# A change to a kernel

A Trainium2 kernel in raw Bass. Each change is traced through the code before it is run; then its result is given, and at the end why.

## The inputs

The reference program's inputs, by name, type and shape:

~~~text
x: float32 [2500, 256]
src: int32 [82500]
dst: int32 [82500]
edge_attr_256: float32 [82500, 256]
L0_gnn_We1: float32 [256, 512]
L0_gnn_be1: float32 [512]
L0_gnn_We2: float32 [512, 256]
L0_gnn_be2: float32 [256]
L0_gnn_Wn1: float32 [256, 512]
L0_gnn_bn1: float32 [512]
L0_gnn_Wn2: float32 [512, 256]
L0_gnn_bn2: float32 [256]
L0_gnn_eps: float32 [1]
~~~

## The kernel

This version passes the check below. Parts that the changes do not touch are left out, as marked.

~~~python
from contextlib import ExitStack
import concourse.bass as bass
from concourse import mybir
ALU = mybir.AluOpType
ACT = mybir.ActivationFunctionType
AX = mybir.AxisListType
F32 = mybir.dt.float32
F32R = mybir.dt.float32r
I32 = mybir.dt.int32
P = 128
NODES = 2500
EDGES = 82500
F = 256
HID = 512
EB = 512
J = EB // P
Q = 32
S = EB // Q
KF = F // P
KH = HID // P
BLOCKS = -(-EDGES // EB)
OVERLAP = BLOCKS * EB - EDGES
WIN = -(-NODES // P)
TAILN = NODES - (WIN - 1) * P
GROUPS = WIN // J
LOOP = (BLOCKS - 4) // 2
LN_EPS = 1e-5
FAR = 8192.0
def gnn_program(nc, x, src, dst, edge, We1, be1, We2, be2, Wn1, bn1, Wn2, bn2, eps, out):
    assert WIN % J == 0 and BLOCKS % 2 == 0 and BLOCKS > P and EB == 4 * P
    ctx = ExitStack()
    with ctx:
        def sb(name, shape, dt=F32):
            return ctx.enter_context(nc.sbuf_tensor(name, shape, dt))
        def bank(name, shape):
            return ctx.enter_context(nc.psum_tensor(name, shape, F32))
        def sem(name):
            return ctx.enter_context(nc.semaphore(name))
        htab = nc.dram_tensor("h_rows", (WIN * P, F), F32, kind="Internal").ap()
        wtab = nc.dram_tensor("windows", (2 * P, 2), I32, kind="Internal").ap()
        h_sb = sb("h_sb", [P, WIN, F])
        acc = sb("acc", [P, WIN, F])
        w1 = {k: [sb(f"w1{k}_{p}", [P, KF, HID], F32R) for p in ("hi", "lo")] for k in ("e", "n")}
        w2 = {k: [sb(f"w2{k}_{p}", [P, KH, F], F32R) for p in ("hi", "lo")] for k in ("e", "n")}
        b1 = {k: sb(f"b1{k}", [P, KH]) for k in ("e", "n")}
        b2 = {k: sb(f"b2{k}", [P, F]) for k in ("e", "n")}
        ep1 = sb("ep1", [P, 1])
# ... lines 48 to 54 left out
        hg = [sb(f"hg{i}", [P, J, F]) for i in range(2)]
# ... lines 56 to 58 left out
        sel = [sb(f"sel{i}", [P, J, P], F32R) for i in range(2)]
        sel_x = sb("sel_x", [P, J, P], F32R)
        node_id = sb("node_id", [P, WIN * P])
        part_id = sb("part_id", [P, 1])
        ident = sb("ident", [P, P])
        dst_i, src_i, dst_f, src_f, dst_far = (
            h_sb[:, 4 * n:4 * n + 4, :].rearrange("p t f -> p (t f)").rearrange("p (c e) -> p c e", c=2)
            for n in range(5))
        dst_i, src_i = dst_i.bitcast(I32), src_i.bitcast(I32)
        lim_f = sb("lim_f", [P, 2, 2])
        lim_i = sb("lim_i", [P, 2, 2], I32)
        win_i = sb("win_i", [P, 2, 2], I32)
        win_n = sb("win_n", [P, 2, 2], I32)
        win_row = sb("win_row", [1, 2 * BLOCKS], I32)
        dst_col = sb("dst_col", [P, BLOCKS, J])
        src_col = sb("src_col", [P, BLOCKS, J], I32)
        idx_now = [sb(f"idx_now{i}", [P, J], I32) for i in range(2)]
        stats = sb("stats", [P, WIN, 6])
        mv = sb("mv", [P, WIN, 2])
# ... lines 78 to 85 left out
        psH = [bank(f"psH{i}", [P, EB]) for i in range(3)]
        psM = [bank(f"psM{q}", [P, 2, F]) for q in range(2)]
        psA = bank("psA", [P, EB])
        H_BANK = [0, 1, 2, 0]
        x_in = [sem(f"x_in{g}") for g in range(GROUPS)]
        src_in = sem("src_in")
        dst_in = sem("dst_in")
# ... lines 93 to 97 left out
        wtab_out = sem("wtab_out")
        wrow_in = sem("wrow_in")
# ... lines 100 to 106 left out
        dst_float = sem("dst_float")
        src_T = sem("src_T")
        dst_T = sem("dst_T")
        src_cols = sem("src_cols")
        dst_cols = sem("dst_cols")
        win_done = sem("win_done")
        ln_var = sem("ln_var")
        ln_sqrt = sem("ln_sqrt")
        ln_z = sem("ln_z")
        acc_relu = sem("acc_relu")
        acc_init = sem("acc_init")
        h_done = sem("h_done")
        eps_done = sem("eps_done")
        whi_done = sem("whi_done")
        wlo_done = sem("wlo_done")
# ... lines 122 to 134 left out
        sel_done = sem("sel_done")
        agg_done = sem("agg_done")
        added = sem("added")
        selx_done = sem("selx_done")
# ... lines 139 to 145 left out
        def staged(t, k):
            return t[:, :, :].rearrange("p a b -> p (a b)").rearrange("p (k h) -> p k h", k=k)
        def rows(t):
            return t.rearrange("(t p) f -> p t f", p=P)
        W1_IN, W2_IN, WN1_IN, WN2_IN = w_in
        FULLN = (WIN - 1) * P
        @block.sync
        def _(sp):
            sp.wait_ge(pads_done, 3)
            last = BLOCKS - 1 - P
            sp.dma_start(src_i[:, 0, :], src[0:P * EB].rearrange("(s e) -> s e", e=EB)).then_inc(src_in, 16)
            sp.dma_start(src_i[0:last, 1, :],
                         src[P * EB:(BLOCKS - 1) * EB].rearrange("(s e) -> s e", e=EB)).then_inc(src_in, 16)
            sp.dma_start(src_i[last:last + 1, 1, :],
                         src[EDGES - EB:EDGES].rearrange("(o e) -> o e", o=1)).then_inc(src_in, 16)
            for g in range(GROUPS):
                full = min((g + 1) * EB, FULLN)
                sp.dma_start(acc[:, g * J:full // P, :], rows(x[g * EB:full, :])).then_inc(x_in[g], 16)
            sp.dma_start(acc[0:TAILN, WIN - 1, :], x[FULLN:NODES, :]).then_inc(x_in[GROUPS - 1], 16)
            def load(par, start):
                for q in range(P // Q):
                    sp.dma_start(e_in[par][q * Q:(q + 1) * Q, :, :],
                                 edge[bass.ds(start, EB), 2 * Q * q:2 * Q * (q + 1)].rearrange(
                                     "(s g) f -> s g f", g=S)).then_inc(e_loaded[par], 16)
            load(0, 0)
            load(1, EB)
            sp.dma_start(dst_i[:, 0, :], dst[0:P * EB].rearrange("(s e) -> s e", e=EB)).then_inc(dst_in, 16)
            sp.dma_start(dst_i[0:last, 1, :],
                         dst[P * EB:(BLOCKS - 1) * EB].rearrange("(s e) -> s e", e=EB)).then_inc(dst_in, 16)
            sp.dma_start(dst_i[last:last + 1, 1, OVERLAP:EB],
                         dst[(BLOCKS - 1) * EB:EDGES].rearrange("(o e) -> o e", o=1)).then_inc(dst_in, 16)
            for g in range(GROUPS):
                sp.wait_ge(h_done, g + 1)
                sp.dma_start(rows(htab[g * EB:(g + 1) * EB, :]), h_sb[:, g * J:(g + 1) * J, :]
                             ).then_inc(htab_out, 16)
            sp.wait_ge(win_done, 2)
            sp.dma_start(wtab.rearrange("(c p) w -> p c w", p=P), win_n[:, :, :]).then_inc(wtab_out, 16)
            sp.wait_ge(wtab_out, 16)
            sp.dma_start(win_row[:, :], wtab[0:BLOCKS, :].rearrange("(o b) w -> o (b w)", o=1)).then_inc(wrow_in, 16)
            with sp.Fori(0, (BLOCKS - 4) // 2) as i:
                for par in range(2):
                    sp.wait_ge(tr_done, 2 * i + par + 1)
# ... lines 188 to 192 left out
            def x_again(g):
                if g < 2:
                    sp.wait_ge(pre_done, 2 * (BLOCKS - 2 + g) + 2)
                if (g + 1) * J < WIN:
                    sp.dma_start(hg[g % 2][:, :, :], rows(x[g * EB:(g + 1) * EB, :])).then_inc(x_back[g % 2], 16)
                else:
                    sp.dma_start(hg[g % 2][:, 0:J - 1, :], rows(x[g * EB:FULLN, :])).then_inc(x_back[g % 2], 16)
                    sp.dma_start(hg[g % 2][0:TAILN, J - 1, :], x[FULLN:NODES, :]).then_inc(x_back[g % 2], 16)
            x_again(0)
            x_again(1)
            for g in range(GROUPS):
                for q in range(2):
                    t0 = g * J + 2 * q
                    sp.wait_ge(pre_done, 2 * (BLOCKS + g) + q + 1)
                    if t0 + 2 < WIN:
                        sp.dma_start(rows(out[t0 * P:(t0 + 2) * P, :]), pre[q][:, :, :]).then_inc(out_done[q], 16)
                    else:
                        sp.dma_start(out[t0 * P:(t0 + 1) * P, :], pre[q][:, 0, :]).then_inc(out_done[q], 16)
                        sp.dma_start(out[(t0 + 1) * P:NODES, :], pre[q][0:TAILN, 1, :]).then_inc(out_done[q], 16)
                if g + 2 < GROUPS:
                    x_again(g + 2)
            sp.wait_ge(out_done[0], 16 * GROUPS)
            sp.wait_ge(out_done[1], 16 * (GROUPS + 1))
        @block.gpsimd
        def _(pool):
            nc.gpsimd.iota(part_id[:, :], [[0, 1]], base=0, channel_multiplier=1,
                           allow_small_or_imprecise_dtypes=True).then_inc(iota_done, 1)
            nc.gpsimd.iota(node_id[:, 0:P], [[1, P]], base=0, channel_multiplier=0,
                           allow_small_or_imprecise_dtypes=True).then_inc(iota_done, 1)
            nc.gpsimd.iota(node_id[:, P:WIN * P], [[1, (WIN - 1) * P]], base=P, channel_multiplier=0,
                           allow_small_or_imprecise_dtypes=True).then_inc(iota_wide, 1)
            def gather(b, rnd, par, wait=True):
                if wait:
                    pool.wait_ge(pre_done, 2 * b - 2)
# ... lines 227 to 234 left out
                        in_offset=bass.IndirectOffsetOnAxis(ap=idx_now[par][:, j:j + 1], axis=0),
                    ).then_inc(gathered[par], 16)
            pool.wait_ge(small_in, 80)
            for g in range(GROUPS):
                pool.wait_ge(acc_relu, g + 1)
                nc.gpsimd.tensor_tensor(
                    h_sb[:, g * J:(g + 1) * J, :], acc[:, g * J:(g + 1) * J, :],
                    b2["e"][:, :].rearrange("p (o f) -> p o f", o=1).to_broadcast([P, J, F]),
                    ALU.add).then_inc(h_done, 1)
            pool.wait_ge(src_cols, 2)
            pool.wait_ge(wlo_done, 2)
            pool.wait_ge(htab_out, 16 * GROUPS)
            gather(0, 0, 0, wait=False)
            gather(1, 0, 1, wait=False)
# ... lines 249 to 252 left out
        def _(pe):
            pe.wait_ge(ident_done, 1)
            def index_T(tab, banks, ready, done):
                pe.wait_ge(ready, 1)
                for c in range(2):
                    for j in range(J):
                        last = nc.tensor.transpose(
                            banks[c][:, j * P:(j + 1) * P], tab[:, c, j * P:(j + 1) * P], ident[:, :])
                    last.then_inc(done, 1)
            def T(g):
                for k in range(KF):
                    if g > 0:
                        pe.wait_ge(nlo_done, 2 * g + k - 1)
                    for j in range(J):
                        last = nc.tensor.transpose(psT[k][:, j * P:(j + 1) * P],
                                                   acc[:, g * J + j, k * P:(k + 1) * P], ident[:, :])
                    last.then_inc(t_done, 1)
            def M1(b, par, kind, first=False):
                hi, lo = w1[kind]
                if kind == "e":
                    pe.wait_ge(elo_done, b + 1)
                else:
                    pe.wait_ge(nlo_done, 2 * (b - BLOCKS) + 2)
                for m in range(KH):
                    if m == 3:
                        pe.wait_ge(hfull_done, 4 * b + 1)
                    elif not first:
                        pe.wait_ge(hfull_done, 4 * b if m == 0 else 4 * b - 3 + m)
                    ps = psH[H_BANK[m]][:, :]
                    c = slice(m * P, (m + 1) * P)
                    for k in range(KF):
                        nc.tensor.matmul(ps, hi[:, k, c], eT_hi[par][:, k, :], start=(k == 0), stop=False)
                        nc.tensor.matmul(ps, hi[:, k, c], eT_lo[par][:, k, :], start=False, stop=False)
                        last = nc.tensor.matmul(ps, lo[:, k, c], eT_hi[par][:, k, :],
                                                start=False, stop=(k == KF - 1))
                    last.then_inc(m1_done, 1)
            def M2(b, par, kind, first=False):
                hi, lo = w2[kind]
                pe.wait_ge(hlo_done, 4 * b + 4)
                for j in range(J):
                    if j % 2 == 0 and not first:
                        pe.wait_ge(pre_done, 2 * b - 1 + j // 2)
                    ps = psM[j // 2][:, j % 2, :]
                    c = slice(j * P, (j + 1) * P)
                    for k in range(KH):
                        nc.tensor.matmul(ps, hid_hi[par][:, k, c], hi[:, k, :], start=(k == 0), stop=False)
                        nc.tensor.matmul(ps, hid_hi[par][:, k, c], lo[:, k, :], start=False, stop=False)
                        last = nc.tensor.matmul(ps, hid_lo[par][:, k, c], hi[:, k, :],
                                                start=False, stop=(k == KH - 1))
                    last.then_inc(m2_done, 1)
            extra = pe.alloc_register("pe_further_windows")
            pe.reg_mov(extra, 0)
            def sum_window(par, s):
                for j in range(J):
                    nc.tensor.matmul(psA[:, 0:F], s[:, j, :], msg_hi[par][:, j, :], start=(j == 0), stop=False)
                    last = nc.tensor.matmul(psA[:, 0:F], s[:, j, :], msg_lo[par][:, j, :],
                                            start=False, stop=(j == J - 1))
                return last
            def AGG(b, par, first=False):
                more = pe.value_load(win_row[0:1, bass.ds(2 * b + 1, 1)], min_val=0, max_val=WIN - 1)
                before = pe.snap(extra, min_val=0, max_val=BLOCKS * WIN)
                pe.wait_ge(mlo_done, 2 * b + 2)
                pe.wait_ge(sel_done, b + 1)
                if not first:
                    pe.wait_ge(added, b)
                    pe.wait_ge(addedx, before + 1)
                sum_window(par, sel[par]).then_inc(agg_done, 1)
                return before, more
            def AGGX(b, par, state):
                before, more = state
                with pe.If(more > 0):
                    with pe.Fori(1, more + 1) as w:
                        pe.wait_ge(added, b + 1)
                        pe.wait_ge(selx_done, before + w)
                        pe.wait_ge(addedx, before + w)
                        sum_window(par, sel_x).then_inc(aggx_done, 1)
                pe.reg_add(extra, extra, more)
            index_T(src_f, [psA[:, :], psH[2][:, :]], src_float, src_T)
            index_T(dst_f, [psM[q][:, :, :].rearrange("p a b -> p (a b)") for q in range(2)],
                    dst_float, dst_T)
            pe.wait_ge(src_cols, 2)
            pe.wait_ge(wlo_done, 1)
            M1(0, 0, "e", first=True)
            M1(1, 1, "e")
            pe.wait_ge(wlo_done, 2)
            pe.wait_ge(dst_cols, 2)
            M2(0, 0, "e", first=True)
            pe.wait_ge(wrow_in, 16)
            M1(2, 0, "e")
            state = AGG(0, 0, first=True)
            M2(1, 1, "e")
# ... lines 344 to 358 left out
            n_all = pe.snap(extra, min_val=0, max_val=BLOCKS * WIN)
            pe.wait_ge(added, BLOCKS)
            pe.wait_ge(addedx, n_all + 1)
            pe.wait_ge(wlo_done, 4)
# ... lines 363 to 372 left out
        def _(act):
# ... lines 374 to 385 left out
            act.dma_start(eps_t[:, :], eps.rearrange("(o f) -> o f", o=1).to_broadcast([P, 1])
                          ).then_inc(small_in, 16)
            def w_hi(w_sem, loads, stage, k, dest):
                act.wait_ge(w_sem, 16 * loads)
                nc.scalar.copy(dest[:, :, :], staged(stage, k)).then_inc(whi_done, 1)
            def E_HI(b, par, first=False):
                act.wait_ge(tr_done, b + 1)
                if not first:
                    act.wait_ge(m1_done, 4 * b - 4)
                nc.scalar.copy(eT_hi[par][:, :, :], eT[:, :, :]).then_inc(ehi_done, 1)
            def NODE_HI(g):
                for k in range(KF):
                    act.wait_ge(t_done, 2 * g + k + 1)
                    act.wait_ge(m1_done, 4 * (BLOCKS + g) - 4)
                    nc.scalar.copy(eT_hi[g % 2][:, k, :], psT[k][:, :]).then_inc(nhi_done, 1)
            def HIDDEN(b, par, kind, first=0):
                if not first:
                    act.wait_ge(m2_done, 4 * b - 4)
                for m in range(KH):
                    act.wait_ge(m1_done, 4 * b + m + 1)
                    nc.scalar.activation(hid_hi[par][:, m, :], psH[H_BANK[m]][:, :], ACT.Relu,
                                         bias=b1[kind][:, m:m + 1])
                    if first < 2 or m >= 2:
                        act.wait_ge(hlo_done, 4 * b + m - 1)
                    nc.scalar.activation(hid[:, m % 2, :], psH[H_BANK[m]][:, :], ACT.Relu,
                                         bias=b1[kind][:, m:m + 1]).then_inc(hfull_done, 1)
            def MSG_HI(b, par):
                for q in range(2):
                    act.wait_ge(pre_done, 2 * b + q + 1)
                    nc.scalar.activation(msg_hi[par][:, 2 * q:2 * q + 2, :], pre[q][:, :, :], ACT.Relu
                                         ).then_inc(mhi_done, 1)
            w_hi(W1_IN, P // Q, hg[0], KF, w1["e"][0])
            w_hi(W2_IN, 1, hg[1], KH, w2["e"][0])
            act.wait_ge(ln_var, 1)
            nc.scalar.activation(std0[:, :], var_e[:, :], ACT.Sqrt).then_inc(ln_sqrt, 1)
            E_HI(0, 0, first=True)
            for g in range(GROUPS):
                act.wait_ge(ln_z, g + 1)
                nc.scalar.activation(acc[:, g * J:(g + 1) * J, :], h_sb[:, g * J:(g + 1) * J, :], ACT.Relu
                                     ).then_inc(acc_relu, 1)
            act.wait_ge(small_in, 80)
            HIDDEN(0, 0, "e", first=2)
            E_HI(1, 1, first=True)
            HIDDEN(1, 1, "e", first=1)
            E_HI(2, 0)
            act.wait_ge(eps_done, 1)
            for g in range(GROUPS):
                act.wait_ge(h_done, g + 1)
                nc.scalar.activation(acc[:, g * J:(g + 1) * J, :], acc[:, g * J:(g + 1) * J, :], ACT.Copy,
                                     scale=ep1[:, 0:1]).then_inc(acc_init, 1)
            MSG_HI(0, 0)
            with act.Fori(0, LOOP) as i:
                for u in range(2):
# ... lines 439 to 445 left out
            MSG_HI(b - 1, 1)
            act.wait_ge(tr_done, BLOCKS)
            act.dma_start(staged(e_in[0], KF), Wn1.rearrange("(k p) h -> p k h", p=P)).then_inc(WN1_IN, 16)
            act.dma_start(staged(e_in[1], KH), Wn2.rearrange("(k p) h -> p k h", p=P)).then_inc(WN2_IN, 16)
            HIDDEN(b + 1, 1, "e")
            MSG_HI(b, 0)
# ... lines 452 to 460 left out
        def _(dve):
            step = [0]
            def chain(ins):
                step[0] += 1
                ins.then_inc(prep, 1)
                dve.wait_ge(prep, step[0])
            nc.vector.memset(src_i[:, 1, :], 0).then_inc(pads_done, 1)
            nc.vector.memset(dst_i[:, 1, :], -1).then_inc(pads_done, 1)
            nc.vector.memset(acc[:, WIN - 1, :], 0.0).then_inc(pads_done, 1)
# ... lines 470 to 472 left out
            def index_float(to, table):
                return nc.vector.tensor_copy(to.rearrange("b c (g s) -> b c g s", s=Q),
                                             table.rearrange("b c (s g) -> b c g s", s=Q))
            def index_cols(banks, col, ready, done):
                for c in range(2):
                    many = min(P, BLOCKS - c * P)
                    dve.wait_ge(ready, c + 1)
                    nc.vector.tensor_copy(col[:, c * P:c * P + many, :],
                                          banks[c].rearrange("p (j b) -> p b j", j=J)[:, 0:many, :]
                                          ).then_inc(done, 1)
            def w_lo(n, stage, k, hi, lo):
                dve.wait_ge(whi_done, n + 1)
                nc.vector.tensor_tensor(lo[:, :, :], staged(stage, k), hi[:, :, :].bitcast(F32), ALU.subtract
                                        ).then_inc(wlo_done, 1)
            def TR(b, rnd, par):
                dve.wait_ge(e_loaded[par], (P // Q) * 16 * (rnd + 1))
                if type(b) is not int or b > 0:
                    dve.wait_ge(elo_done, b)
                nc.vector.transpose(eT[:, :, :].rearrange("p k (g s) -> p g k s", s=Q),
                                    e_in[par][:, :, :].rearrange("p g (k r) -> p g k r", r=Q)
                                    ).then_inc(tr_done, 1)
            def E_LO(b, par, first=False):
                dve.wait_ge(ehi_done, b + 1)
                if not first:
                    dve.wait_ge(m1_done, 4 * b - 4)
                nc.vector.tensor_tensor(eT_lo[par][:, :, :], eT[:, :, :], eT_hi[par][:, :, :].bitcast(F32),
                                        ALU.subtract).then_inc(elo_done, 1)
            def NODE_LO(g):
                for k in range(KF):
                    dve.wait_ge(nhi_done, 2 * g + k + 1)
                    dve.wait_ge(m1_done, 4 * (BLOCKS + g) - 4)
                    nc.vector.tensor_tensor(eT_lo[g % 2][:, k, :], psT[k][:, :],
                                            eT_hi[g % 2][:, k, :].bitcast(F32), ALU.subtract
                                            ).then_inc(nlo_done, 1)
            def HID_LO(b, par, first=False):
                for m in range(KH):
                    dve.wait_ge(hfull_done, 4 * b + m + 1)
                    if m == 0 and not first:
                        dve.wait_ge(m2_done, 4 * b - 4)
                    nc.vector.tensor_tensor(hid_lo[par][:, m, :], hid[:, m % 2, :],
                                            hid_hi[par][:, m, :].bitcast(F32), ALU.subtract).then_inc(hlo_done, 1)
            def MSG(b, rnd, par):
                for q in range(2):
                    dve.wait_ge(m2_done, 4 * b + 2 * q + 2)
                    if q == 0:
                        dve.wait_ge(gathered[par], 16 * J * rnd + 16 * J)
                    nc.vector.tensor_tensor(pre[q][:, :, :], psM[q][:, :, :], hg[par][:, 2 * q:2 * q + 2, :],
                                            ALU.add).then_inc(pre_done, 1)
                for q in range(2):
                    dve.wait_ge(mhi_done, 2 * b + q + 1)
                    nc.vector.scalar_tensor_tensor(msg_lo[par][:, 2 * q:2 * q + 2, :], pre[q][:, :, :], 0.0,
                                                   msg_hi[par][:, 2 * q:2 * q + 2, :].bitcast(F32),
                                                   ALU.max, ALU.subtract).then_inc(mlo_done, 1)
            extra = dve.alloc_register("dve_further_windows")
            dve.reg_mov(extra, 0)
            def select(dest, b, w):
                return nc.vector.tensor_tensor(
                    dest[:, :, :],
                    node_id[:, bass.ds(w * P, P)].rearrange("p (o c) -> p o c", o=1).to_broadcast([P, J, P]),
                    dst_col[:, bass.ds(b, 1), :].rearrange("p o j -> p j o").to_broadcast([P, J, P]),
                    ALU.is_equal)
            def add_window(w):
                a = acc[:, bass.ds(w, 1), :].rearrange("p o f -> p (o f)")
                return nc.vector.tensor_tensor(a, psA[:, 0:F], a, ALU.add)
            def windows(b):
                w_first = dve.value_load(win_row[0:1, bass.ds(2 * b, 1)], min_val=0, max_val=WIN - 1)
                more = dve.value_load(win_row[0:1, bass.ds(2 * b + 1, 1)], min_val=0, max_val=WIN - 1)
                return w_first, more
            further = dve.alloc_register("dve_further_window")
            def window_at(w_first, k):
                dve.reg_add(further, w_first, k)
                return dve.snap(further, min_val=0, max_val=WIN - 1)
            def SEL(b, par, w, first=False):
                w_first, more = w
                if not first:
                    dve.wait_ge(agg_done, b - 1)
                select(sel[par], b, w_first).then_inc(sel_done, 1)
                with dve.If(more > 0):
                    select(sel_x, b, window_at(w_first, 1)).then_inc(selx_done, 1)
            def ADD(b, w):
                w_first, more = w
                dve.wait_ge(agg_done, b + 1)
                add_window(w_first).then_inc(added, 1)
            def ADDX(b, w):
                w_first, more = w
                with dve.If(more > 0):
                    before = dve.snap(extra, min_val=0, max_val=BLOCKS * WIN)
                    with dve.Fori(1, more + 1) as k:
                        dve.wait_ge(aggx_done, before + k)
                        add_window(window_at(w_first, k)).then_inc(addedx, 1)
                        with dve.If(more > k):
                            select(sel_x, b, window_at(w_first, k + 1)).then_inc(selx_done, 1)
                dve.reg_add(extra, extra, more)
            dve.wait_ge(src_in, 48)
            index_float(src_f, src_i).then_inc(src_float, 1)
            for g in range(GROUPS):
                dve.wait_ge(x_in[g], 32 if g == GROUPS - 1 else 16)
                for t in range(g * J, (g + 1) * J):
                    last = nc.vector.bn_stats(stats[:, t, :], acc[:, t, :])
                if g == 0:
                    index_cols([psA[:, :], psH[2][:, :]], src_col, src_T, src_cols)
            chain(last)
            for t in range(WIN):
                last = nc.vector.bn_aggr(mv[:, t, :], stats[:, t, :])
            chain(last)
            nc.vector.tensor_scalar(var_e[:, :], mv[:, :, 1], LN_EPS, None, ALU.add).then_inc(ln_var, 1)
            TR(0, 0, 0)
            w_lo(0, hg[0], KF, *w1["e"])
            w_lo(1, hg[1], KH, *w2["e"])
            dve.wait_ge(dst_in, 48)
            index_float(dst_f, dst_i).then_inc(dst_float, 1)
            dve.wait_ge(ln_sqrt, 1)
            chain(nc.vector.reciprocal(std1[:, :], std0[:, :]))
            chain(nc.vector.tensor_tensor(std1[:, :], std1[:, :], var_e[:, :], ALU.mult))
            chain(nc.vector.tensor_tensor(std1[:, :], std1[:, :], std0[:, :], ALU.add))
            chain(nc.vector.tensor_scalar(std2[:, :], std1[:, :], 0.5, None, ALU.mult))
            chain(nc.vector.reciprocal(rstd[:, :], std2[:, :]))
            E_LO(0, 0, first=True)
            dve.wait_ge(dst_float, 1)
            chain(nc.vector.tensor_scalar(dst_far[:, :, :], dst_f[:, :, :], 0.0, FAR, ALU.is_lt, ALU.mult))
            chain(nc.vector.tensor_tensor(dst_far[:, :, :], dst_far[:, :, :], dst_f[:, :, :], ALU.add))
            nc.vector.tensor_reduce(lim_f[:, :, 0:1], dst_far[:, :, :], AX.X, ALU.min)
            chain(nc.vector.tensor_reduce(lim_f[:, :, 1:2], dst_f[:, :, :], AX.X, ALU.max))
            chain(nc.vector.tensor_copy(lim_i[:, :, :], lim_f[:, :, :]))
            chain(nc.vector.tensor_scalar(win_i[:, :, :], lim_i[:, :, :], 7, None, ALU.arith_shift_right))
            nc.vector.tensor_copy(win_n[:, :, 0:1], win_i[:, :, 0:1]).then_inc(win_done, 1)
            nc.vector.tensor_tensor(win_n[:, :, 1:2], win_i[:, :, 1:2], win_i[:, :, 0:1], ALU.subtract
                                    ).then_inc(win_done, 1)
            dve.wait_ge(dst_T, 2)
            for g in range(GROUPS):
                for t in range(g * J, (g + 1) * J):
                    last = nc.vector.tensor_scalar(h_sb[:, t, :], acc[:, t, :], mv[:, t, 0:1], rstd[:, t:t + 1],
                                                   ALU.subtract, ALU.mult)
                last.then_inc(ln_z, 1)
            dve.wait_ge(small_in, 80)
            nc.vector.tensor_scalar(ep1[:, :], eps_t[:, :], 1.0, None, ALU.add).then_inc(eps_done, 1)
            TR(1, 0, 1)
            HID_LO(0, 0, first=True)
            E_LO(1, 1, first=True)
            index_cols([psM[q][:, :, :].rearrange("p a b -> p (a b)") for q in range(2)],
                       dst_col, dst_T, dst_cols)
            TR(2, 1, 0)
            HID_LO(1, 1, first=True)
            E_LO(2, 0)
            MSG(0, 0, 0)
            nc.vector.memset(mark[:, :], 0.0).then_inc(addedx, 1)
            dve.wait_ge(iota_wide, 1)
            dve.wait_ge(wrow_in, 16)
            dve.wait_ge(acc_init, GROUPS)
            def iteration(b, half, u, first=False):
                if type(b) is not int or b + 1 < BLOCKS:
                    TR(b + 1, half + u, 1 - u)
                w = windows(b - 2)
                SEL(b - 2, u, w, first=first)
                if type(b) is not int or b < BLOCKS:
                    HID_LO(b, u)
                ADD(b - 2, w)
                if type(b) is not int or b + 1 < BLOCKS:
                    E_LO(b + 1, 1 - u)
                if type(b) is not int or b - 1 < BLOCKS:
                    MSG(b - 1, half - 1 + u, 1 - u)
                ADDX(b - 2, w)
# ... lines 635 to 645 left out
            for g in range(GROUPS + 1):
# ... lines 647 to 649 left out
                if g < GROUPS:
                    dve.wait_ge(x_back[g % 2], 16 * (g // 2 + 1 + (g == GROUPS - 1)))
                    xb = hg[g % 2][:, :, :]
                    nc.vector.tensor_tensor(
# ... lines 654 to 665 left out
_INS = ["x", "src", "dst", "edge_attr_256", "L0_gnn_We1", "L0_gnn_be1", "L0_gnn_We2", "L0_gnn_be2",
        "L0_gnn_Wn1", "L0_gnn_bn1", "L0_gnn_Wn2", "L0_gnn_bn2", "L0_gnn_eps"]
def kernel(**inputs):
# ... lines 669 to 674 left out
    for name in _INS:
        a = _np.ascontiguousarray(inputs[name])
        arrays[f"in_{name}_dram"] = a
        args.append(nc.dram_tensor(f"in_{name}_dram", a.shape, _mybir.dt.from_np(a.dtype), kind="ExternalInput").ap())
    args.append(nc.dram_tensor("out_0_dram", (NODES, F), _mybir.dt.float32, kind="ExternalOutput").ap())
# ... lines 680 to 683 left out
~~~

## The check

Each version is built for the chip and then run in the instruction-level simulator with its race detector on. The run must end, and the outputs must be finite and agree with the reference within bounds. A version can fail by a data race, a semaphore race, a deadlock, NaN or inf, wrong values, a read of memory that it has not written, or a refusal by the build. The simulator fills memory that was never written with NaN and refuses most reads of bytes that still belong to an earlier tile.

## Change 1, to the kernel above

~~~diff
--- before.py
+++ after.py
@@ -23,9 +23,10 @@
 WIN = -(-NODES // P)
 TAILN = NODES - (WIN - 1) * P
 GROUPS = WIN // J
+POOL_GROUPS = 3
 LOOP = (BLOCKS - 4) // 2
 LN_EPS = 1e-5
-FAR = 8192.0
+FAR = 8192
 def gnn_program(nc, x, src, dst, edge, We1, be1, We2, be2, Wn1, bn1, Wn2, bn2, eps, out):
     assert WIN % J == 0 and BLOCKS % 2 == 0 and BLOCKS > P and EB == 4 * P
     ctx = ExitStack()
@@ -37,7 +38,8 @@
         def sem(name):
             return ctx.enter_context(nc.semaphore(name))
         htab = nc.dram_tensor("h_rows", (WIN * P, F), F32, kind="Internal").ap()
-        wtab = nc.dram_tensor("windows", (2 * P, 2), I32, kind="Internal").ap()
+        wtab = nc.dram_tensor("windows", (2 * P, 4), I32, kind="Internal").ap()
+        ltab = nc.dram_tensor("smallest", (2 * P,), I32, kind="Internal").ap()
         h_sb = sb("h_sb", [P, WIN, F])
         acc = sb("acc", [P, WIN, F])
         w1 = {k: [sb(f"w1{k}_{p}", [P, KF, HID], F32R) for p in ("hi", "lo")] for k in ("e", "n")}
@@ -61,16 +63,24 @@
         node_id = sb("node_id", [P, WIN * P])
         part_id = sb("part_id", [P, 1])
         ident = sb("ident", [P, P])
-        dst_i, src_i, dst_f, src_f, dst_far = (
+        dst_i = sb("dst_i", [P, 2, EB], I32)
+        dst_f = sb("dst_f", [P, 2, EB])
+        src_i, src_f = (
             h_sb[:, 4 * n:4 * n + 4, :].rearrange("p t f -> p (t f)").rearrange("p (c e) -> p c e", c=2)
-            for n in range(5))
-        dst_i, src_i = dst_i.bitcast(I32), src_i.bitcast(I32)
+            for n in range(2))
+        src_i = src_i.bitcast(I32)
         lim_f = sb("lim_f", [P, 2, 2])
         lim_i = sb("lim_i", [P, 2, 2], I32)
         win_i = sb("win_i", [P, 2, 2], I32)
-        win_n = sb("win_n", [P, 2, 2], I32)
-        win_row = sb("win_row", [1, 2 * BLOCKS], I32)
+        wide = sb("wide", [P, 2, 2])
+        win_t = sb("win_t", [P, 2, 4], I32)
+        lo_mod = sb("lo_mod", [P, 2], I32)
+        win_row = sb("win_row", [1, 4 * BLOCKS], I32)
+        lo_row = sb("lo_row", [P, BLOCKS], I32)
+        in_first = sb("in_first", [P, BLOCKS])
+        in_next = sb("in_next", [P, BLOCKS])
         dst_col = sb("dst_col", [P, BLOCKS, J])
+        mod_col = sb("mod_col", [P, BLOCKS, J])
         src_col = sb("src_col", [P, BLOCKS, J], I32)
         idx_now = [sb(f"idx_now{i}", [P, J], I32) for i in range(2)]
         stats = sb("stats", [P, WIN, 6])
@@ -115,7 +125,8 @@
         ln_z = sem("ln_z")
         acc_relu = sem("acc_relu")
         acc_init = sem("acc_init")
-        h_done = sem("h_done")
+        h_pool = sem("h_pool")
+        h_dve = sem("h_dve")
         eps_done = sem("eps_done")
         whi_done = sem("whi_done")
         wlo_done = sem("wlo_done")
@@ -158,16 +169,16 @@
                          src[P * EB:(BLOCKS - 1) * EB].rearrange("(s e) -> s e", e=EB)).then_inc(src_in, 16)
             sp.dma_start(src_i[last:last + 1, 1, :],
                          src[EDGES - EB:EDGES].rearrange("(o e) -> o e", o=1)).then_inc(src_in, 16)
-            for g in range(GROUPS):
-                full = min((g + 1) * EB, FULLN)
-                sp.dma_start(acc[:, g * J:full // P, :], rows(x[g * EB:full, :])).then_inc(x_in[g], 16)
-            sp.dma_start(acc[0:TAILN, WIN - 1, :], x[FULLN:NODES, :]).then_inc(x_in[GROUPS - 1], 16)
             def load(par, start):
                 for q in range(P // Q):
                     sp.dma_start(e_in[par][q * Q:(q + 1) * Q, :, :],
                                  edge[bass.ds(start, EB), 2 * Q * q:2 * Q * (q + 1)].rearrange(
                                      "(s g) f -> s g f", g=S)).then_inc(e_loaded[par], 16)
             load(0, 0)
+            for g in range(GROUPS):
+                full = min((g + 1) * EB, FULLN)
+                sp.dma_start(acc[:, g * J:full // P, :], rows(x[g * EB:full, :])).then_inc(x_in[g], 16)
+            sp.dma_start(acc[0:TAILN, WIN - 1, :], x[FULLN:NODES, :]).then_inc(x_in[GROUPS - 1], 16)
             load(1, EB)
             sp.dma_start(dst_i[:, 0, :], dst[0:P * EB].rearrange("(s e) -> s e", e=EB)).then_inc(dst_in, 16)
             sp.dma_start(dst_i[0:last, 1, :],
@@ -175,13 +186,21 @@
             sp.dma_start(dst_i[last:last + 1, 1, OVERLAP:EB],
                          dst[(BLOCKS - 1) * EB:EDGES].rearrange("(o e) -> o e", o=1)).then_inc(dst_in, 16)
             for g in range(GROUPS):
-                sp.wait_ge(h_done, g + 1)
+                if g < POOL_GROUPS:
+                    sp.wait_ge(h_pool, g + 1)
+                else:
+                    sp.wait_ge(h_dve, g - POOL_GROUPS + 1)
                 sp.dma_start(rows(htab[g * EB:(g + 1) * EB, :]), h_sb[:, g * J:(g + 1) * J, :]
                              ).then_inc(htab_out, 16)
-            sp.wait_ge(win_done, 2)
-            sp.dma_start(wtab.rearrange("(c p) w -> p c w", p=P), win_n[:, :, :]).then_inc(wtab_out, 16)
-            sp.wait_ge(wtab_out, 16)
-            sp.dma_start(win_row[:, :], wtab[0:BLOCKS, :].rearrange("(o b) w -> o (b w)", o=1)).then_inc(wrow_in, 16)
+            sp.wait_ge(win_done, 4)
+            sp.dma_start(wtab.rearrange("(c p) w -> p c w", p=P), win_t[:, :, :]).then_inc(wtab_out, 16)
+            with nc.allow_non_contiguous_dma(reason="256 numbers, once"):
+                sp.dma_start(ltab.rearrange("(c p) -> p c", p=P), lo_mod[:, :]).then_inc(wtab_out, 16)
+            sp.wait_ge(wtab_out, 32)
+            sp.dma_start(win_row[:, :], wtab[0:BLOCKS, :].rearrange("(o b) w -> o (b w)", o=1)
+                         ).then_inc(wrow_in, 16)
+            sp.dma_start(lo_row[:, :], ltab[0:BLOCKS].rearrange("(o b) -> o b", o=1).to_broadcast([P, BLOCKS])
+                         ).then_inc(wrow_in, 16)
             with sp.Fori(0, (BLOCKS - 4) // 2) as i:
                 for par in range(2):
                     sp.wait_ge(tr_done, 2 * i + par + 1)
@@ -235,12 +254,12 @@
                         in_offset=bass.IndirectOffsetOnAxis(ap=idx_now[par][:, j:j + 1], axis=0),
                     ).then_inc(gathered[par], 16)
             pool.wait_ge(small_in, 80)
-            for g in range(GROUPS):
+            for g in range(POOL_GROUPS):
                 pool.wait_ge(acc_relu, g + 1)
                 nc.gpsimd.tensor_tensor(
                     h_sb[:, g * J:(g + 1) * J, :], acc[:, g * J:(g + 1) * J, :],
                     b2["e"][:, :].rearrange("p (o f) -> p o f", o=1).to_broadcast([P, J, F]),
-                    ALU.add).then_inc(h_done, 1)
+                    ALU.add).then_inc(h_pool, 1)
             pool.wait_ge(src_cols, 2)
             pool.wait_ge(wlo_done, 2)
             pool.wait_ge(htab_out, 16 * GROUPS)
@@ -309,7 +328,7 @@
                                             start=False, stop=(j == J - 1))
                 return last
             def AGG(b, par, first=False):
-                more = pe.value_load(win_row[0:1, bass.ds(2 * b + 1, 1)], min_val=0, max_val=WIN - 1)
+                more = pe.value_load(win_row[0:1, bass.ds(4 * b + 1, 1)], min_val=0, max_val=WIN - 1)
                 before = pe.snap(extra, min_val=0, max_val=BLOCKS * WIN)
                 pe.wait_ge(mlo_done, 2 * b + 2)
                 pe.wait_ge(sel_done, b + 1)
@@ -328,16 +347,16 @@
                         sum_window(par, sel_x).then_inc(aggx_done, 1)
                 pe.reg_add(extra, extra, more)
             index_T(src_f, [psA[:, :], psH[2][:, :]], src_float, src_T)
-            index_T(dst_f, [psM[q][:, :, :].rearrange("p a b -> p (a b)") for q in range(2)],
-                    dst_float, dst_T)
             pe.wait_ge(src_cols, 2)
             pe.wait_ge(wlo_done, 1)
             M1(0, 0, "e", first=True)
+            index_T(dst_f, [psM[q][:, :, :].rearrange("p a b -> p (a b)") for q in range(2)],
+                    dst_float, dst_T)
             M1(1, 1, "e")
             pe.wait_ge(wlo_done, 2)
             pe.wait_ge(dst_cols, 2)
             M2(0, 0, "e", first=True)
-            pe.wait_ge(wrow_in, 16)
+            pe.wait_ge(wrow_in, 32)
             M1(2, 0, "e")
             state = AGG(0, 0, first=True)
             M2(1, 1, "e")
@@ -426,13 +445,16 @@
             act.wait_ge(small_in, 80)
             HIDDEN(0, 0, "e", first=2)
             E_HI(1, 1, first=True)
+            act.wait_ge(eps_done, 1)
+            for g in range(GROUPS):
+                if g < POOL_GROUPS:
+                    act.wait_ge(h_pool, g + 1)
+                else:
+                    act.wait_ge(h_dve, g - POOL_GROUPS + 1)
+                nc.scalar.activation(acc[:, g * J:(g + 1) * J, :], acc[:, g * J:(g + 1) * J, :], ACT.Copy,
+                                     scale=ep1[:, 0:1]).then_inc(acc_init, 1)
             HIDDEN(1, 1, "e", first=1)
             E_HI(2, 0)
-            act.wait_ge(eps_done, 1)
-            for g in range(GROUPS):
-                act.wait_ge(h_done, g + 1)
-                nc.scalar.activation(acc[:, g * J:(g + 1) * J, :], acc[:, g * J:(g + 1) * J, :], ACT.Copy,
-                                     scale=ep1[:, 0:1]).then_inc(acc_init, 1)
             MSG_HI(0, 0)
             with act.Fori(0, LOOP) as i:
                 for u in range(2):
@@ -525,80 +547,81 @@
                                                    ALU.max, ALU.subtract).then_inc(mlo_done, 1)
             extra = dve.alloc_register("dve_further_windows")
             dve.reg_mov(extra, 0)
-            def select(dest, b, w):
+            def select(dest, col, b, start):
                 return nc.vector.tensor_tensor(
                     dest[:, :, :],
-                    node_id[:, bass.ds(w * P, P)].rearrange("p (o c) -> p o c", o=1).to_broadcast([P, J, P]),
-                    dst_col[:, bass.ds(b, 1), :].rearrange("p o j -> p j o").to_broadcast([P, J, P]),
+                    node_id[:, bass.ds(start, P)].rearrange("p (o c) -> p o c", o=1).to_broadcast([P, J, P]),
+                    col[:, bass.ds(b, 1), :].rearrange("p o j -> p j o").to_broadcast([P, J, P]),
                     ALU.is_equal)
             def add_window(w):
                 a = acc[:, bass.ds(w, 1), :].rearrange("p o f -> p (o f)")
                 return nc.vector.tensor_tensor(a, psA[:, 0:F], a, ALU.add)
             def windows(b):
-                w_first = dve.value_load(win_row[0:1, bass.ds(2 * b, 1)], min_val=0, max_val=WIN - 1)
-                more = dve.value_load(win_row[0:1, bass.ds(2 * b + 1, 1)], min_val=0, max_val=WIN - 1)
-                return w_first, more
+                w_first = dve.value_load(win_row[0:1, bass.ds(4 * b, 1)], min_val=0, max_val=WIN - 1)
+                more = dve.value_load(win_row[0:1, bass.ds(4 * b + 1, 1)], min_val=0, max_val=WIN - 1)
+                two = dve.value_load(win_row[0:1, bass.ds(4 * b + 2, 1)], min_val=0, max_val=1)
+                return w_first, more, two
             further = dve.alloc_register("dve_further_window")
             def window_at(w_first, k):
                 dve.reg_add(further, w_first, k)
                 return dve.snap(further, min_val=0, max_val=WIN - 1)
             def SEL(b, par, w, first=False):
-                w_first, more = w
-                if not first:
-                    dve.wait_ge(agg_done, b - 1)
-                select(sel[par], b, w_first).then_inc(sel_done, 1)
+                w_first, more, _ = w
                 with dve.If(more > 0):
-                    select(sel_x, b, window_at(w_first, 1)).then_inc(selx_done, 1)
+                    if not first:
+                        dve.wait_ge(agg_done, b - 1)
+                    select(sel[par], dst_col, b, w_first * P).then_inc(sel_done, 1)
+                    select(sel_x, dst_col, b, window_at(w_first, 1) * P).then_inc(selx_done, 1)
+                with dve.Else():
+                    if not first:
+                        dve.wait_ge(agg_done, b - 1)
+                    select(sel[par], mod_col, b, 0).then_inc(sel_done, 1)
             def ADD(b, w):
-                w_first, more = w
-                dve.wait_ge(agg_done, b + 1)
-                add_window(w_first).then_inc(added, 1)
+                w_first, _, two = w
+                with dve.If(two > 0):
+                    both = ((w_first, in_first), (window_at(w_first, 1), in_next))
+                    dve.wait_ge(agg_done, b + 1)
+                    for w, mask in both:
+                        a = acc[:, bass.ds(w, 1), :].rearrange("p o f -> p (o f)")
+                        last = nc.vector.scalar_tensor_tensor(a, psA[:, 0:F], mask[:, bass.ds(b, 1)], a,
+                                                              ALU.mult, ALU.add)
+                    last.then_inc(added, 1)
+                with dve.Else():
+                    dve.wait_ge(agg_done, b + 1)
+                    add_window(w_first).then_inc(added, 1)
             def ADDX(b, w):
-                w_first, more = w
+                w_first, more, _ = w
                 with dve.If(more > 0):
                     before = dve.snap(extra, min_val=0, max_val=BLOCKS * WIN)
                     with dve.Fori(1, more + 1) as k:
                         dve.wait_ge(aggx_done, before + k)
                         add_window(window_at(w_first, k)).then_inc(addedx, 1)
                         with dve.If(more > k):
-                            select(sel_x, b, window_at(w_first, k + 1)).then_inc(selx_done, 1)
+                            select(sel_x, dst_col, b, window_at(w_first, k + 1) * P).then_inc(selx_done, 1)
                 dve.reg_add(extra, extra, more)
             dve.wait_ge(src_in, 48)
             index_float(src_f, src_i).then_inc(src_float, 1)
+            TR(0, 0, 0)
+            w_lo(0, hg[0], KF, *w1["e"])
+            index_cols([psA[:, :], psH[2][:, :]], src_col, src_T, src_cols)
+            E_LO(0, 0, first=True)
             for g in range(GROUPS):
                 dve.wait_ge(x_in[g], 32 if g == GROUPS - 1 else 16)
                 for t in range(g * J, (g + 1) * J):
                     last = nc.vector.bn_stats(stats[:, t, :], acc[:, t, :])
-                if g == 0:
-                    index_cols([psA[:, :], psH[2][:, :]], src_col, src_T, src_cols)
             chain(last)
             for t in range(WIN):
                 last = nc.vector.bn_aggr(mv[:, t, :], stats[:, t, :])
             chain(last)
             nc.vector.tensor_scalar(var_e[:, :], mv[:, :, 1], LN_EPS, None, ALU.add).then_inc(ln_var, 1)
-            TR(0, 0, 0)
-            w_lo(0, hg[0], KF, *w1["e"])
             w_lo(1, hg[1], KH, *w2["e"])
-            dve.wait_ge(dst_in, 48)
-            index_float(dst_f, dst_i).then_inc(dst_float, 1)
             dve.wait_ge(ln_sqrt, 1)
             chain(nc.vector.reciprocal(std1[:, :], std0[:, :]))
             chain(nc.vector.tensor_tensor(std1[:, :], std1[:, :], var_e[:, :], ALU.mult))
             chain(nc.vector.tensor_tensor(std1[:, :], std1[:, :], std0[:, :], ALU.add))
             chain(nc.vector.tensor_scalar(std2[:, :], std1[:, :], 0.5, None, ALU.mult))
             chain(nc.vector.reciprocal(rstd[:, :], std2[:, :]))
-            E_LO(0, 0, first=True)
-            dve.wait_ge(dst_float, 1)
-            chain(nc.vector.tensor_scalar(dst_far[:, :, :], dst_f[:, :, :], 0.0, FAR, ALU.is_lt, ALU.mult))
-            chain(nc.vector.tensor_tensor(dst_far[:, :, :], dst_far[:, :, :], dst_f[:, :, :], ALU.add))
-            nc.vector.tensor_reduce(lim_f[:, :, 0:1], dst_far[:, :, :], AX.X, ALU.min)
-            chain(nc.vector.tensor_reduce(lim_f[:, :, 1:2], dst_f[:, :, :], AX.X, ALU.max))
-            chain(nc.vector.tensor_copy(lim_i[:, :, :], lim_f[:, :, :]))
-            chain(nc.vector.tensor_scalar(win_i[:, :, :], lim_i[:, :, :], 7, None, ALU.arith_shift_right))
-            nc.vector.tensor_copy(win_n[:, :, 0:1], win_i[:, :, 0:1]).then_inc(win_done, 1)
-            nc.vector.tensor_tensor(win_n[:, :, 1:2], win_i[:, :, 1:2], win_i[:, :, 0:1], ALU.subtract
-                                    ).then_inc(win_done, 1)
-            dve.wait_ge(dst_T, 2)
+            dve.wait_ge(src_T, 2)
             for g in range(GROUPS):
                 for t in range(g * J, (g + 1) * J):
                     last = nc.vector.tensor_scalar(h_sb[:, t, :], acc[:, t, :], mv[:, t, 0:1], rstd[:, t:t + 1],
@@ -606,19 +629,56 @@
                 last.then_inc(ln_z, 1)
             dve.wait_ge(small_in, 80)
             nc.vector.tensor_scalar(ep1[:, :], eps_t[:, :], 1.0, None, ALU.add).then_inc(eps_done, 1)
+            dve.wait_ge(dst_in, 48)
+            index_float(dst_f, dst_i).then_inc(dst_float, 1)
+            for g in range(POOL_GROUPS, GROUPS):
+                dve.wait_ge(acc_relu, g + 1)
+                nc.vector.tensor_tensor(
+                    h_sb[:, g * J:(g + 1) * J, :], acc[:, g * J:(g + 1) * J, :],
+                    b2["e"][:, :].rearrange("p (o f) -> p o f", o=1).to_broadcast([P, J, F]),
+                    ALU.add).then_inc(h_dve, 1)
             TR(1, 0, 1)
             HID_LO(0, 0, first=True)
             E_LO(1, 1, first=True)
             index_cols([psM[q][:, :, :].rearrange("p a b -> p (a b)") for q in range(2)],
                        dst_col, dst_T, dst_cols)
+            dve.wait_ge(dst_float, 1)
+            chain(nc.vector.tensor_scalar(dst_i[:, :, :], dst_i[:, :, :], FAR - 1, None, ALU.bitwise_and))
+            nc.vector.tensor_reduce(lim_f[:, :, 0:1], dst_i[:, :, :], AX.X, ALU.min)
+            chain(nc.vector.tensor_reduce(lim_f[:, :, 1:2], dst_f[:, :, :], AX.X, ALU.max))
+            chain(nc.vector.tensor_copy(lim_i[:, :, :], lim_f[:, :, :]))
+            nc.vector.tensor_scalar(win_i[:, :, :], lim_i[:, :, :], 7, None, ALU.arith_shift_right)
+            chain(nc.vector.tensor_tensor(wide[:, :, 0:1], lim_f[:, :, 1:2], lim_f[:, :, 0:1], ALU.subtract))
+            chain(nc.vector.tensor_scalar(wide[:, :, 1:2], wide[:, :, 0:1], float(P), None, ALU.is_ge))
+            nc.vector.tensor_copy(win_t[:, :, 0:1], win_i[:, :, 0:1]).then_inc(win_done, 1)
+            nc.vector.scalar_tensor_tensor(lo_mod[:, :], win_i[:, :, 0], -float(P), lim_f[:, :, 0],
+                                           ALU.mult, ALU.add).then_inc(win_done, 1)
+            chain(nc.vector.tensor_tensor(wide[:, :, 0:1], win_i[:, :, 1:2], win_i[:, :, 0:1], ALU.subtract))
+            chain(nc.vector.tensor_tensor(wide[:, :, 1:2], wide[:, :, 0:1], wide[:, :, 1:2], ALU.mult))
+            nc.vector.tensor_copy(win_t[:, :, 1:2], wide[:, :, 1:2])
+            nc.vector.memset(win_t[:, :, 3:4], 0).then_inc(win_done, 1)
+            nc.vector.tensor_tensor(win_t[:, :, 2:3], wide[:, :, 0:1], wide[:, :, 1:2], ALU.subtract
+                                    ).then_inc(win_done, 1)
             TR(2, 1, 0)
             HID_LO(1, 1, first=True)
             E_LO(2, 0)
+            dst_ci = dst_i[:, :, :].rearrange("p c e -> p (c e)")[:, 0:BLOCKS * J]
+            col = dst_col[:, :, :].rearrange("p b j -> p (b j)")
+            mod = mod_col[:, :, :].rearrange("p b j -> p (b j)")
+            dve.wait_ge(dst_cols, 2)
+            chain(nc.vector.tensor_copy(dst_ci, col))
+            chain(nc.vector.tensor_scalar(dst_ci, dst_ci, 7, None, ALU.arith_shift_right))
+            chain(nc.vector.scalar_tensor_tensor(mod, dst_ci, -float(P), col, ALU.mult, ALU.add))
+            over = dst_f[:, 0, 0:J]
+            chain(nc.vector.tensor_scalar(over, dst_col[:, BLOCKS - 1, :], 0.0, float(FAR), ALU.is_lt, ALU.mult))
+            chain(nc.vector.tensor_tensor(mod_col[:, BLOCKS - 1, :], mod_col[:, BLOCKS - 1, :], over, ALU.add))
             MSG(0, 0, 0)
             nc.vector.memset(mark[:, :], 0.0).then_inc(addedx, 1)
             dve.wait_ge(iota_wide, 1)
-            dve.wait_ge(wrow_in, 16)
+            dve.wait_ge(wrow_in, 32)
             dve.wait_ge(acc_init, GROUPS)
+            nc.vector.tensor_scalar(in_first[:, :], lo_row[:, :], part_id[:, 0:1], None, ALU.is_le)
+            chain(nc.vector.tensor_scalar(in_next[:, :], lo_row[:, :], part_id[:, 0:1], None, ALU.is_gt))
             def iteration(b, half, u, first=False):
                 if type(b) is not int or b + 1 < BLOCKS:
                     TR(b + 1, half + u, 1 - u)
~~~

### Trace

1. The diff, in order.
 - Constants: `POOL_GROUPS = 3`; `FAR` becomes the integer 8192.
 - DRAM: `wtab` widens to 4 columns; new `ltab` of 256 numbers.
 - SBUF: `dst_i` and `dst_f` leave `h_sb`; `src_i`, `src_f` take `h_sb` slots 0-3 and 4-7; new `wide`, `win_t`, `lo_mod`, `lo_row`, `in_first`, `in_next`, `mod_col`.
 - Semaphores: `h_done` splits into `h_pool` and `h_dve`.
 - sync: x loads follow `load(0, 0)`; htab stores wait on the split semaphores; window tables go out and back with counts 4, 32, 32.
 - gpsimd: the b2 add covers 3 of 5 groups.
 - PE: index stride 4; `index_T(dst_f...)` moves after `M1(0)`; `wrow_in` 32.
 - ACT: the `acc_init` loop moves ahead of `HIDDEN(1, 1...)`.
 - DVE helpers: `select`, `windows`, `SEL`, `ADD`, `ADDX` gain the two-window path.
 - DVE preamble: `TR(0)`, `w_lo(0)`, `index_cols(src)` and `E_LO(0)` move ahead of the statistics; the dst work moves later; mask building is added.

2. Constants. BLOCKS = ceil(82500/512) = 162, OVERLAP = 444, WIN = 20, GROUPS = 5, `last` = 33. Row 33 of chunk 1 is block 161, and its first 444 destinations stay -1.

3. Padding in the new limits. `dst_i & 8191` turns -1 into 8191, so the minimum ignores padding; the maximum is taken from `dst_f`, where -1 is harmless. The operand is an integer because `FAR` now is; the Trainium skill's page on DVE scalar operands says bit-vector mode takes an immediate as a raw 32-bit pattern. `index_float(dst_f, dst_i)` reads `dst_i` earlier, and `dve.wait_ge(dst_float, 1)` precedes the in-place write, so the order holds.

4. Could a padded edge match a row in `mod_col`? For -1: -1 >> 7 = -1, mod = 128 - 1 = 127, which would match node 127. `over` adds 8192 in block 161, giving 8319, outside 0..127. Blocks 0..160 have no padding. Sound.

5. Two-window arithmetic. With span < 128 and two windows, `wide[1]` = 0, `more` = 0, `two` = 1. First-window nodes have mod >= `lo_mod`, next-window nodes have mod < `lo_mod`; `in_first` is `lo_row <= part_id` and `in_next` is `lo_row > part_id`. With span >= 128, `more` = the window difference and `two` = 0. All four columns of `win_t` are written before the fourth `win_done`: the increments come from column 0, `lo_mod`, the column 3 memset and column 2, and the column 1 copy stands ahead of the memset on the same FIFO engine.

6. `ADD` operands. `scalar_tensor_tensor(a, psA[:, 0:F], mask, a, ...)` has one PSUM tensor input, one SBUF tensor and a [P, 1] scalar, which respects one PSUM tensor input per VectorE instruction. Whether the builder takes `mask[:, bass.ds(b, 1)]` with a register `b` as a scalar, or `dve.Else()`, is not settled by the printed lines, and nothing here rests on it.

7. Aliasing of `h_sb`. `src_f` is read by the PE transposes; LayerNorm's write into `h_sb` sits behind `dve.wait_ge(src_T, 2)`. The removed `dst_T` wait protected dst data that no longer lies in `h_sb`.

8. The moved DVE preamble, traced against the other queues. DVE now issues:
 - `index_float(src_f, src_i)`, after `src_in` 48, raising `src_float` to 1.
 - `TR(0, 0, 0)`: waits `e_loaded[0]` at 64, which four DMAs of `load(0, 0)` supply; raises `tr_done` to 1.
 - `w_lo(0, ...)`: waits `whi_done` 1, from ACT's first `w_hi`, which waits only for its weight DMAs.
 - `index_cols(... src_T, src_cols)`: waits `src_T` 1 and 2, from PE's first `index_T`, which needs `ident_done` and `src_float`. Both can be met.
 - `E_LO(0, 0, first=True)`: `dve.wait_ge(ehi_done, b + 1)`, that is `ehi_done` >= 1.

9. Who raises `ehi_done` to 1? The printed increment is in `E_HI`: `nc.scalar.copy(eT_hi[par]..., eT...).then_inc(ehi_done, 1)`. ACT's order, printed without a gap there and untouched by the diff, is `w_hi(W1_IN...)`, `w_hi(W2_IN...)`, `act.wait_ge(ln_var, 1)`, the `Sqrt` into `std0`, then `E_HI(0, 0, first=True)`. The ACT hunk begins only at `act.wait_ge(small_in, 80)`, below that call. So the first `E_HI` stands behind `ln_var` >= 1.

10. Who raises `ln_var`? DVE: `nc.vector.tensor_scalar(var_e[:, :], mv[:, :, 1], LN_EPS, ...).then_inc(ln_var, 1)`. In the new order it follows the `bn_stats` loop and the `bn_aggr` loop, and both follow `E_LO(0, 0, first=True)`. DVE is parked on `ehi_done` before reaching it.

11. Could anything break the ring? The old order had `ln_var` first, then `TR(0)`, the `w_lo` calls, and `E_LO(0)` after the reciprocal chain, so ACT was released before DVE asked for `ehi_done`. Hidden ACT lines 374-385 come before `E_HI` is defined, and the hidden loop lines come after the wait. A wait on a queue holds all that follows it on that queue: the Trainium skill's overview gives each engine its own instruction stream, with semaphores as the only link, so ACT cannot take `E_HI` early.

12. Remaining engines. PE passes `src_cols` 2 and `wlo_done` 1, then stops in `M1(0)` at `pe.wait_ge(elo_done, 1)`, which only the stuck `E_LO(0)` raises. Pool stops at `acc_relu` 1, behind `ln_z`. SP finishes its loads and stops at `h_pool` 1. All of these trail the DVE/ACT ring.

13. The other moved waits. ACT's moved `acc_init` loop needs `h_dve` 2, which DVE raises before `TR(1)`, and `eps_done`, raised earlier; `E_HI(1)` needs `tr_done` 2 from `TR(1)`, which follows the `h_dve` adds, whose `acc_relu` waits are met before. PE's `index_T(dst_f...)` after `M1(0)` needs `dst_float`, raised before the `h_dve` adds. No second ring appears there.

14. Weighing. The ring is DVE at `ehi_done` >= 1 (in `E_LO(0)`) against ACT at `ln_var` >= 1 (before `E_HI(0)`), each holding the instruction that frees the other. It depends on no timing and comes in the preamble, ahead of any use of the new window path. The forecast is a deadlock in which the run never ends.

Verdict before the run: it deadlocks (chance of passing: 3 in 100).

### Result

The version deadlocked.

~~~text
DeadlockException: Deadlock detected!
simulate(): machine quiescent with 62 timeline(s) still parked — deadlock:
  core 0 I-1654: parked on SemWait { wait: SyncWait { sync_type: semaphore, id: 133, ant_name: Some("ln_var"), wait_mode: sem_ge_imm, wait_value: Some(1), wait_reg: None }, receive_overhead_ns: 8 }
  core 0 I-198: parked on SemWait { wait: SyncWait { sync_type: semaphore, id: 136, ant_name: Some("acc_relu"), wait_mode: sem_ge_imm, wait_value: Some(1), wait_reg: None }, receive_overhead_ns: 35 }
  core 0 I-2019: parked on SemWait { wait: SyncWait { sync_type: semaphore, id: 144, ant_name: Some("ehi_done"), wait_mode: sem_ge_imm, wait_value: Some(1), wait_reg: None }, receive_overhead_ns: 7 }
[cut]
~~~

## Trying a fix

Step 10 closes the ring begun in steps 8 and 9. I-1654's `ln_var` >= 1 is ACT's wait; the `ehi_done` >= 1 of I-2019 is DVE's; I-198's `acc_relu` trails. The message is cut. ACT must yield: returning `E_LO(0)` would undo the early start.

~~~diff
--- before.py
+++ after.py
@@ -436,7 +436,7 @@
             w_hi(W1_IN, P // Q, hg[0], KF, w1["e"][0])
             w_hi(W2_IN, 1, hg[1], KH, w2["e"][0])
+            E_HI(0, 0, first=True)
             act.wait_ge(ln_var, 1)
             nc.scalar.activation(std0[:, :], var_e[:, :], ACT.Sqrt).then_inc(ln_sqrt, 1)
-            E_HI(0, 0, first=True)
             for g in range(GROUPS):
                 act.wait_ge(ln_z, g + 1)
~~~

`E_HI(0, 0, first=True)` now needs only the two weight casts and `tr_done` >= 1, which `TR(0, 0, 0)` raises before DVE's `E_LO(0)`. DVE then reaches `ln_var` and frees the `Sqrt`. No count changes and no new buffer appears. The build already accepted the two-window code, but its masks, `mod_col` and `Else` branches have not run to the end, and some loop lines are left out; a second fault there is the main risk. Chance of passing: 84 in 100.

The patched version passed the check.

The pass confirms that the ring is gone: DVE already issued `E_LO(0)` before it raised `ln_var`, so `E_HI(0)` ahead of that wait adds no order between the engines. The patch cures the fault and gives up no part of the change. Putting `E_LO(0)` back below the `var_e` instruction would also mend it, at the cost of that move. The patched version was not run on a chip, and no run tested another hunk alone.

## Why change 1 failed

One instruction stream per engine, joined only by semaphores, is the rule that decides it, from the Trainium skill's architecture overview. The ring depends on no timing, so a chip would hang too (not run). Before the change DVE raised `ln_var` ahead of both `TR(0, 0, 0)` and `E_LO(0, 0, first=True)`, so ACT was released first.

The trace in hindsight. Steps 8 to 11 decided it, and they hold. Step 12's Pool stop is in the printed message; its PE and SP stops are not in the printed part. The recount holds: 162 blocks, 444 padded entries, 2 groups added on DVE. Step 4's "node 127" is inexact: in `mod_col` a 127 matches row 127 of the block's window, whichever window that is; 8319 still matches no row. Step 6 left open whether the builder takes the register-indexed mask scalar and `dve.Else()`; the failing version was built and simulated, and the patched version, which keeps both, passed. That pass is also in line with steps 4, 5 and 13, on the simulator and for the inputs of the check.

To carry over. When an instruction with a wait is moved earlier on one engine's queue, find the increment that meets the wait and list every wait standing before it on the other engine's queue. None of those may need, directly or through another engine's queue, something the first engine now issues after the moved instruction.
